# A change to a kernel

A Trainium2 kernel in raw Bass for eight cores. Each change is traced through the code before it is run; then its result is given, and at the end why.

## The inputs

From the reference program:

~~~python
kernel_name = 'mk_recurrent_d1_jaxref_1024_9f5075'
def setup_inputs(seed: int = 0):
    np.random.seed(seed)
    _w = jnp.asarray
    def _L0_attn_setup():
        import jax, jax.numpy as jnp
        import numpy as np
        DECAY_MIN = 0.9
        DECAY_MAX = 0.999
        def _reference_tuple_inner(x, Wq, Wk, Wv, Wo, bo, Wg, bg, decay_param):
            B, L, D = x.shape
            M = Wq.shape[1]
            decay = DECAY_MIN + jax.nn.sigmoid(decay_param) * (DECAY_MAX - DECAY_MIN)
            q = x @ Wq
            k = x @ Wk
            v = x @ Wv
            gates = jax.nn.sigmoid(x @ Wg + bg)[..., 0]
            S0 = jnp.zeros((B, M, M), x.dtype)
            def scan_fn(S, inp):
                q_t, k_t, v_t, g_t = inp
                gk = k_t * g_t[:, None]
                gv = v_t * g_t[:, None]
                S = decay * S + gk[:, :, None] * gv[:, None, :]
                out_t = jnp.einsum('bd,bde->be', q_t, S)
                return (S, out_t)
            S_final, outs = jax.lax.scan(scan_fn, S0, (q.transpose(1, 0, 2), k.transpose(1, 0, 2), v.transpose(1, 0, 2), gates.T))
            outs = outs.transpose(1, 0, 2)
            y = outs @ Wo + bo
            return (y, S_final)
        key = jax.random.key(seed)
        ks = jax.random.split(key, 6)
        B, L, D, M = (8, 4096, 1024, 64)
        s = 0.02
        return {'x': jax.random.normal(ks[0], (B, L, D), jnp.float32), 'Wq': jax.random.normal(ks[1], (D, M), jnp.float32) * s, 'Wk': jax.random.normal(ks[2], (D, M), jnp.float32) * s, 'Wv': jax.random.normal(ks[3], (D, M), jnp.float32) * s, 'Wo': jax.random.normal(ks[4], (M, D), jnp.float32) * s, 'bo': jnp.zeros((D,), jnp.float32), 'Wg': jax.random.normal(ks[5], (D, 1), jnp.float32) * s, 'bg': jnp.zeros((1,), jnp.float32), 'decay_param': jnp.full((1,), 0.5, jnp.float32)}
    _L0_attn_in = _L0_attn_setup()
    def _L0_ffn_setup():
        import jax, jax.numpy as jnp
        import numpy as np
        DIM = 1024
        HIDDEN = 3072
        SCALE = 1.0 / 127.0
        def _dequant(w_int, dtype):
            return w_int.astype(dtype) * jnp.asarray(SCALE, dtype)
        key = jax.random.key(seed)
        k_x, k_g, k_u, k_d = jax.random.split(key, 4)
        x = jax.random.normal(k_x, (4, 2048, DIM), dtype=jnp.float32)
        w_gate = jax.random.randint(k_g, (HIDDEN, DIM), -127, 128, dtype=jnp.int32)
        w_up = jax.random.randint(k_u, (HIDDEN, DIM), -127, 128, dtype=jnp.int32)
        w_down = jax.random.randint(k_d, (DIM, HIDDEN), -127, 128, dtype=jnp.int32)
        return {'x': x, 'w_gate': w_gate, 'w_up': w_up, 'w_down': w_down}
    _L0_ffn_in = _L0_ffn_setup()
    _d = {
        "L0_attn_x": _L0_attn_in["x"],
        "L0_attn_Wq": _L0_attn_in["Wq"],
        "L0_attn_Wk": _L0_attn_in["Wk"],
        "L0_attn_Wv": _L0_attn_in["Wv"],
        "L0_attn_Wo": _L0_attn_in["Wo"],
        "L0_attn_bo": _L0_attn_in["bo"],
        "L0_attn_Wg": _L0_attn_in["Wg"],
        "L0_attn_bg": _L0_attn_in["bg"],
        "L0_attn_decay_param": _L0_attn_in["decay_param"],
        "L0_ffn_w_gate": _L0_ffn_in["w_gate"],
        "L0_ffn_w_up": _L0_ffn_in["w_up"],
        "L0_ffn_w_down": _L0_ffn_in["w_down"],
    }
    _x0 = _d["L0_attn_x"]
    _d["L0_attn_x"] = jax.random.normal(jax.random.fold_in(jax.random.key(seed), 1), (4, 4096, 1024), dtype=_x0.dtype)
    del _x0
    return _d
~~~

## The kernel

This version passes the check below. Parts that the changes do not touch are left out, as marked.

~~~python
import numpy as np
import ml_dtypes
from contextlib import ExitStack
import concourse.bass as bass
import concourse.mybir as mybir
from concourse.bass_utils import run_bass_kernel_spmd
F32 = mybir.dt.float32
F16 = mybir.dt.float16
BF16 = mybir.dt.bfloat16
I32 = mybir.dt.int32
AF = mybir.ActivationFunctionType
OP = mybir.AluOpType
D = 1024
M = 64
H = 3072
N = 2048
NH = N // 2
NCH = N // 128
HCH = NCH // 2
NDC = D // 128
NHC = H // 128
WC = 194
NXS = 4
NGU = 5
NPAIR = NHC // 2
NCST = 64 + 192 + 4 + NCH + 2
QS = float(np.float32(1.0 / 127.0))
EPS = 1e-5
DECAY_MIN, DECAY_MAX = 0.9, 0.999
SIDE = ("tr", "cw", "kvg", "qkT", "px", "S0", "score", "recur")
PLAIN = [(0, 0), (1, 0), (0, 1), (1, 1)]
def stage_order():
    order = [("x_load", i) for i in range(NXS)]
    order += [("decay_0", 0), ("stats", 0), ("stats", 1), ("norm", 0), ("gu_load", 0),
              ("stats", 2), ("norm", 1), ("tr", 0), ("wa_load", 0),
              ("stats", 3), ("norm", 2), ("gu_load", 1), ("tr", 1), ("norm", 3),
              ("tr", 2), ("tr", 3), ("decay_1", 0)]
    order += [("x_load", i) for i in range(4, 8)]
    order += [("plain", 0), ("stats", 4), ("gu_load", 2), ("norm", 4), ("h", 0),
              ("stats", 5), ("gu_load", 3), ("norm", 5), ("stats", 6)]
    order += [("plain", 1), ("tr", 4), ("kvg", 0), ("norm", 6), ("h", 1), ("stats", 7),
              ("tr", 5), ("kvg", 1), ("norm", 7), ("tr", 6), ("kvg", 2),
              ("gu_load", 4), ("tr", 7), ("kvg", 3)]
    order += [("plain", 2), ("TS_0", 1), ("h", 2), ("kvg", 4), ("px_load", 0)]
    order += [("plain", 3), ("h", 3), ("TS_1", 1), ("kvg", 5), ("decay_2", 0)]
    slots = [[] for _ in range(4 * NPAIR)]
    slots[4] = [("kvg", 6), ("px_load", 1), ("cw", 0)]
    slots[5] = [("kvg", 7)]
    slots[7] = [("gates_0", 0)]
    slots[9] = [("gates_1", 0)]
    slots[12] = [("kvs_v", 0)]
    slots[16] = [("kvs_k", 0)]
    for i in range(16):
        slots[5 + 2 * i].append(("px_sq", i))
        slots[7 + 2 * i].append(("px", i))
        if i % 2 == 1 and i // 2 + 2 < 8:
            slots[7 + 2 * i].append(("px_load", i // 2 + 2))
    for c in range(HCH):
        slots[10 + 2 * c].append(("qkT", c))
    slots[38] += [("px_gates_0", 0)]
    slots[40] += [("px_gates_1", 0)]
    slots[41] += [("px_gates_2", 0)]
    slots[43] += [("S0", 0)]
    slots[44] += [("res_load", 0), ("res_load", 1)]
    for k in range(5):
        slots[43 + k] += [("score", k), ("mask", k)]
        if k > 0:
            slots[43 + k].append(("recur", k - 1))
    for pos in range(4, 4 * NPAIR):
        order.append(("win", pos))
        order += [("wd_load", n) for n in range(NHC) if 6 + n * 3 // 2 == pos]
        order += slots[pos]
    order += [("x_load", 8 + i) for i in range(NXS)]
    between = [[("recur", 4)], [("norm", 8), ("stats", 9), ("recur", 5), ("tr", 8)],
               [("norm", 10), ("x_load", 14), ("stats", 11), ("recur", 6), ("tr", 10)],
               [("norm", 12), ("stats", 13), ("recur", 7), ("tr", 12)],
               [("norm", 14), ("stats", 15), ("tr", 14), ("kvg", 9)],
               [("kvg", 11), ("kvg", 12), ("TS_0", 12)], [("kvg", 14), ("TS_1", 12)], [("qkT", 8)]]
    behind = [[("score", 5), ("mask", 5), ("stats", 8)],
              [("norm", 9), ("x_load", 12), ("x_load", 13), ("stats", 10), ("score", 6), ("mask", 6), ("tr", 9)],
              [("norm", 11), ("x_load", 15), ("stats", 12), ("score", 7), ("mask", 7), ("tr", 11)],
              [("norm", 13), ("stats", 14), ("tr", 13), ("kvg", 8)],
              [("norm", 15), ("tr", 15), ("kvg", 10)], [("kvg", 13)], [("kvg", 15)], [("qkT", 9)]]
    for i in range(HCH):
        if i >= 2:
            order.append(("res_load", i))
        order.append(("down_0", i))
        if i > 0:
            order.append(("final_1", i - 1))
        order += between[i] + [("down_1", i), ("final_0", i)] + behind[i]
    order.append(("final_1", HCH - 1))
    slots = [[] for _ in range(4 * NPAIR)]
    for c in range(2, HCH):
        slots[c].append(("qkT", 8 + c))
    slots[2].append(("gates_0", 1))
    slots[4].append(("gates_1", 1))
    slots[6].append(("kvs_v", 1))
    slots[7].append(("kvs_k", 1))
    for k in range(HCH):
        slots[12 + 3 * k] += [("score", 8 + k), ("mask", 8 + k)]
        slots[14 + 3 * k] += [("recur", 8 + k)]
    for pos in range(4 * NPAIR):
        order += [("win", 4 * NPAIR + pos)] + slots[pos]
    for i in range(HCH):
        order += [("res_load", 8 + i), ("down_0", 8 + i)]
        if i > 0:
            order.append(("final_1", 7 + i))
        order += [("down_1", 8 + i), ("final_0", 8 + i)]
    order.append(("final_1", 15))
    return order
def build_nc():
    nc = bass.Bass("TRN2", target_bir_lowering=False)
    xpfm = nc.dram_tensor("xpfm", [8, 128, NDC * 256], F32, kind="ExternalInput").ap()
    xtm = nc.dram_tensor("xtm", [N, D], F32, kind="ExternalInput").ap()
    wall = nc.dram_tensor("wall", [128, NDC * WC], F32, kind="ExternalInput").ap()
    wob = nc.dram_tensor("wob", [M + 1, D], F32, kind="ExternalInput").ap()
    wgu = nc.dram_tensor("wgu", [NHC, 128, 2048], I32, kind="ExternalInput").ap()
    wdt = nc.dram_tensor("wdt", [NHC, 128, 1024], I32, kind="ExternalInput").ap()
    cst = nc.dram_tensor("cst", [128, NCST], F32, kind="ExternalInput").ap()
    out = nc.dram_tensor("out", [N, D], F32, kind="ExternalOutput").ap()
    order = stage_order()
    with ExitStack() as stack:
        E_ = stack.enter_context
        sb = lambda name, shape, dt: E_(nc.sbuf_tensor(name, shape, dt))
        xnT = sb("xnT", [128, NDC * NH], F16)
        wd = sb("wd", [128, NHC * 1024], BF16)
        hT = sb("hT", [128, NHC * NH], BF16)
        gu = [sb(f"gu{i}", [128, 2048], F16) for i in range(NGU)]
        xs = [sb(f"xs{i}", [128, D], F32) for i in range(NXS)]
        xnt = [sb(f"xnt{i}", [128, D], F16) for i in range(2)]
        xpsq = [sb(f"xpsq{i}", [128, NDC * 128], BF16) for i in range(2)]
        S_w = [sb(f"S_w{i}", [128, 1024], F16) for i in range(4)]
        m5 = [sb(f"m5_{i}", [128, 512], F32) for i in range(2)]
        wa = sb("wa", [128, NDC * WC], BF16)
# ... lines 135 to 174 left out
        bank = [E_(nc.psum_tensor(f"bank{i}", [128, 512], F32)) for i in range(8)]
        W_A, W_B, W_D = bank[4:6], bank[0:2], bank[2:4]
        sem = lambda name: E_(nc.semaphore(name))
        ld_const = sem("ld_const")
        ld_wa = sem("ld_wa")
        ld_wo = sem("ld_wo")
        ld_x = [sem(f"ld_x{i}") for i in range(NXS)]
        ld_xp = [sem(f"ld_xp{i}") for i in range(2)]
        ld_gate = [sem(f"ld_gate{i}") for i in range(NGU)]
        ld_up = [sem(f"ld_up{i}") for i in range(NGU)]
        ld_wd = sem("ld_wd")
        ld_res = [sem(f"ld_res{i}") for i in range(2)]
# ... lines 187 to 200 left out
        pe_m4 = sem("pe_m4")
        pe_m5 = sem("pe_m5")
        pe_m6 = sem("pe_m6")
        pe_m7 = sem("pe_m7")
        pe_down = sem("pe_down")
        pe_wo = sem("pe_wo")
        act_norm = sem("act_norm")
        act_xnT = sem("act_xnT")
        act_qkT = sem("act_qkT")
# ... lines 210 to 234 left out
        dve_T = sem("dve_T")
        dve_S = sem("dve_S")
        dve_add = sem("dve_add")
        dve_h = sem("dve_h")
# ... lines 239 to 246 left out
        def xnT_by_act(i):
            return i % 4 == 0
        def xnT_done(i):
            if xnT_by_act(i):
                return act_xnT, sum(xnT_by_act(j) for j in range(i + 1))
            return dve_xnT, sum(not xnT_by_act(j) for j in range(i + 1))
        def read_out(stage, i):
            if stage == "tr":
                return xnT_done(i)
            sem_of = {"cw": dve_cw, "kvg": dve_kvg, "qkT": act_qkT, "px": dve_px, "S0": dve_S0,
                      "score": dve_mask, "recur": dve_state}
            return sem_of[stage], i + 1
        side_bank, side_free, at = {}, {}, [None, None]
        for n, unit in enumerate(u for u in order if u[0] in SIDE and not (u[0] == "tr" and u[1] < 4)):
            side_bank[unit] = bank[6 + n % 2]
            if at[n % 2]:
                side_free[unit] = read_out(*at[n % 2])
            at[n % 2] = unit
        for i in range(4):
            side_bank["tr", i] = bank[2 + i]
        def gu_loads(idx):
            return 16 * (idx // NGU + 1)
        def hcols(hc, n0, n):
            return slice(hc * NH + n0, hc * NH + n0 + n)
        block = stack.enter_context(nc.Block())
        @block.tensor
        def _(pe):
            def plain(k):
                hc, nh = PLAIN[k]
                buf = gu[hc % NGU]
                gate, up = bank[2 * (k % 3)], bank[2 * (k % 3) + 1]
                if nh == 0:
                    pe.wait_ge(ld_gate[hc % NGU], gu_loads(hc))
                if hc == 0:
                    pe.wait_ge(*xnT_done(nh * 4))
# ... lines 282 to 290 left out
                if nh == 0:
                    pe.wait_ge(ld_up[hc % NGU], gu_loads(hc))
                for dc in range(NDC):
                    mm = pe.matmul(out=up[:], lhsT=buf[:, 1024 + dc * 128:1024 + (dc + 1) * 128],
                                   rhs=xnT[:, dc * NH + nh * 512:dc * NH + nh * 512 + 512],
                                   start=(dc == 0), stop=(dc == NDC - 1))
                mm.then_inc(pe_up, 1)
            def product(out, weight, moving, start):
                for d in range(4):
                    mm = pe.matmul(out=out[:], lhsT=weight(d), rhs=moving(d), start=(start and d == 0),
                                   stop=(d == 3), skip_group_check=True)
                return mm
            def win(k):
                g, q = k // 4, k % 4
                w, half, first = g - 1, g // NPAIR, g in (1, NPAIR)
                buf = [gu[(2 * g + i) % NGU] for i in range(2)]
                A = lambda m, r, c: lambda d: buf[r - 1][:, m * 1024 + (4 * c - 4 + d) * 128:
                                                         m * 1024 + (4 * c - 3 + d) * 128]
                B = lambda r, c: lambda d: xnT[:, (4 * r - 4 + d) * NH + (c - 1) * 512:
                                               (4 * r - 4 + d) * NH + c * 512]
                S = lambda i, m: lambda d: S_w[i - 1][:, m * 512 + d * 128:m * 512 + (d + 1) * 128]
                T = lambda i: lambda d: T_w[i - 1][:, d * 512:(d + 1) * 512]
                if q == 0:
                    if first:
                        pe.wait_ge(ld_gate[2 * g % NGU], gu_loads(2 * g))
                        pe.wait_ge(ld_up[2 * g % NGU], gu_loads(2 * g))
                    if g == NPAIR:
                        pe.wait_ge(dve_sg, 15)
                    else:
                        pe.wait_ge(act_silu, 4 * g)
                    product(W_A[0], A(0, 1, 1), B(1, 1), True).then_inc(pe_m1, 1)
                    if first:
                        pe.wait_ge(dve_S, 4 * w + 1)
                    product(W_D[0], S(1, 0), T(1), True).then_inc(pe_m5, 1)
                    if g == NPAIR:
                        pe.wait_ge(dve_sg, 16)
                    else:
                        pe.wait_ge(dve_h, 4 * g)
                    product(W_A[1], A(1, 1, 1), B(1, 1), True).then_inc(pe_m1, 1)
                    product(W_D[1], S(1, 1), T(1), True).then_inc(pe_m5, 1)
                elif q == 1:
                    if first:
                        pe.wait_ge(dve_S, 4 * w + 2)
                    pe.wait_ge(act_seed, 4 * w + 1)
                    product(W_A[0], S(2, 0), T(2), False).then_inc(pe_m6, 1)
                    product(W_B[0], A(0, 1, 2), B(2, 1), False).then_inc(pe_m2, 1)
                    pe.wait_ge(act_seed, 4 * w + 3)
                    product(W_A[1], S(2, 1), T(2), False).then_inc(pe_m6, 1)
                    product(W_B[1], A(1, 1, 2), B(2, 1), False).then_inc(pe_m2, 1)
                elif q == 2:
                    if first:
                        pe.wait_ge(dve_S, 4 * w + 4)
                    pe.wait_ge(dve_add, 4 * w + 1)
                    product(W_A[0], S(3, 0), T(3), False).then_inc(pe_m7, 1)
                    product(W_D[0], S(4, 0), B(2, 2), False).then_inc(pe_m3, 1)
                    pe.wait_ge(dve_add, 4 * w + 2)
                    product(W_A[1], S(3, 1), T(3), False).then_inc(pe_m7, 1)
                else:
                    if first:
                        pe.wait_ge(dve_T, 4 * half + 4)
                    pe.wait_ge(dve_add, 4 * w + 3)
                    product(W_A[0], A(0, 2, 2), T(4), False).then_inc(pe_m4, 1)
                    product(W_D[1], S(4, 1), B(2, 2), False).then_inc(pe_m3, 1)
                    pe.wait_ge(dve_add, 4 * w + 4)
                    product(W_A[1], A(1, 2, 2), T(4), False).then_inc(pe_m4, 1)
            def down(i, dh):
                for hc in range(NHC):
                    if i % 8 == 0 and dh == 0 and hc == NHC - 2:
                        pe.wait_ge(dve_h, (i // 8 + 1) * 4 * NPAIR)
                    mm = pe.matmul(out=bank[2 * (i % 2) + dh][:],
                                   lhsT=hT[:, hcols(hc, (i % 8) * 128, 128)],
                                   rhs=wd[:, hc * 1024 + dh * 512:hc * 1024 + dh * 512 + 512],
                                   start=(hc == 0), stop=(hc == NHC - 1))
                mm.then_inc(pe_down, 1)
            def down_0(i):
                if i == 0:
                    pe.wait_ge(ld_wd, 16 * NHC)
                if i % 8 >= 2:
                    pe.wait_ge(act_final, 2 * (i - 2) + 2)
                down(i, 0)
            def down_1(i):
                if i == 0:
                    pe.wait_ge(ld_wo, 16)
                if i % 8 >= 1:
                    pe.wait_ge(dve_sg, 2 * i)
                pe.wait_ge(dve_state, i + 1)
                for dh in range(2):
                    mm = pe.matmul(out=bank[4 + dh][:], lhsT=outsa[:, (i % 8) * 128:(i % 8 + 1) * 128],
                                   rhs=wo[:, dh * 512:(dh + 1) * 512], start=True, stop=True)
                mm.then_inc(pe_wo, 1)
                down(i, 1)
            pe.wait_ge(ld_const, 16)
            for stage, i in order:
                ps = side_bank.get((stage, i))
                if (stage, i) in side_free:
                    pe.wait_ge(*side_free[stage, i])
                if stage == "tr":
                    pe.wait_ge(act_norm, i + 1)
                    for dc in range(NDC):
                        mm = pe.transpose(out=ps.bitcast(F16)[:, dc * 128:(dc + 1) * 128],
                                          in_=xnt[i % 2][:, dc * 128:(dc + 1) * 128],
                                          identity=id16)
                    mm.then_inc(pe_tr, 1)
                elif stage == "cw":
                    pe.wait_ge(ld_wa, 16)
                    for dc in range(NDC):
                        mm = pe.matmul(out=ps[:, 0:129], lhsT=mean_w,
                                       rhs=wa[:, dc * WC:dc * WC + 129],
                                       start=(dc == 0), stop=(dc == NDC - 1))
                    mm.then_inc(pe_cw, 1)
                elif stage == "kvg":
                    pe.wait_ge(*xnT_done(i))
                    for dc in range(NDC):
                        c0 = dc * NH + (i % 8) * 128
                        mm = pe.matmul(out=ps[:, 0:WC], lhsT=xnT[:, c0:c0 + 128],
                                       rhs=wa[:, dc * WC:(dc + 1) * WC],
                                       start=(dc == 0), stop=(dc == NDC - 1))
                    mm.then_inc(pe_kvg, 1)
                elif stage == "qkT":
                    c = i % 8
                    pe.wait_ge(dve_kvg, i + 1)
                    pe.transpose(out=ps.bitcast(BF16)[0:M, 0:128], in_=qtk[:, c * 64:(c + 1) * 64],
                                 identity=idb)
                    pe.transpose(out=ps.bitcast(BF16)[0:M, 128:256],
                                 in_=kv[:, c * 128:c * 128 + 64],
                                 identity=idb).then_inc(pe_qkT, 1)
                elif stage == "px":
                    t, c0 = i // 2, i % 2 * 1024
                    if i % 2 == 0:
                        pe.wait_ge(ld_xp[t % 2], 16 * (t // 2 + 1))
                    for dc in range(NDC):
                        pe.matmul(out=ps[:, 0:130], lhsT=xp[t % 2][:, c0 + dc * 128:c0 + (dc + 1) * 128],
# ... lines 423 to 443 left out
                elif stage == "recur":
# ... lines 445 to 448 left out
                    if i == 0:
                        pe.wait_ge(dve_S0, 1)
                    else:
                        pe.wait_ge(dve_state, i)
                    v_c = kvs[:, c * 128 + 64:(c + 1) * 128]
# ... lines 454 to 456 left out
                    pe.matmul(out=ps[0:M, 128:192], lhsT=kvs[:, c * 128:c * 128 + 64], rhs=v_c,
                              start=True, stop=True).then_inc(pe_recur, 1)
                elif stage == "plain":
                    plain(i)
                elif stage == "win":
                    win(i)
                elif stage == "down_0":
                    down_0(i)
                elif stage == "down_1":
                    down_1(i)
        @block.vector
        def _(v):
            def B_blk(r, c):
                return bass.AP(xnT, (4 * r - 4) * NH + (c - 1) * 512, [[NDC * NH, 128], [NH, 4], [1, 512]])
            def A_blk(g, r, c):
                return bass.AP(gu[(2 * g + r - 1) % NGU], (4 * c - 4) * 128,
                               [[2048, 128], [1024, 2], [1, 512]])
            def wait_weights(g, r):
                idx = 2 * g + r - 1
                v.wait_ge(ld_gate[idx % NGU], gu_loads(idx))
                v.wait_ge(ld_up[idx % NGU], gu_loads(idx))
            def S1(g):
                wait_weights(g, 2)
                v.tensor_tensor(out=S_w[0][:], in0=A_blk(g, 2, 1), in1=A_blk(g, 2, 2),
                                op=OP.add).then_inc(dve_S, 1)
            def S2(g):
                wait_weights(g, 1)
                v.wait_ge(dve_S, 4 * (g - 1) + 1)
                v.tensor_tensor(out=S_w[1][:], in0=S_w[0][:], in1=A_blk(g, 1, 1),
                                op=OP.subtract).then_inc(dve_S, 1)
            def S3(g):
                v.tensor_tensor(out=S_w[2][:], in0=A_blk(g, 1, 1), in1=A_blk(g, 2, 1),
                                op=OP.subtract).then_inc(dve_S, 1)
            def S4(g):
                v.wait_ge(dve_S, 4 * (g - 1) + 2)
                v.tensor_tensor(out=S_w[3][:], in0=A_blk(g, 1, 2), in1=S_w[1][:],
                                op=OP.subtract).then_inc(dve_S, 1)
            def h_of(g, r, c, up, silu):
                v.scalar_tensor_tensor(out=hT[:, hcols((2 * g + r - 1) % NHC, (c - 1) * 512, 512)],
                                       in0=up, scalar=QS, in1=silu, op0=OP.mult,
                                       op1=OP.mult).then_inc(dve_h, 1)
            v.memset(econst[:], float(np.exp(-1.0)))
            v.memset(outsa[M:M + 1, :], 1.0)
            v.memset(mhalf[:], -0.5).then_inc(dve_const, 1)
            for stage, i in order:
                ps = side_bank.get((stage, i))
                if stage == "stats":
                    v.wait_ge(ld_x[i % NXS], 16 * (i // NXS + 1))
                    v.bn_stats(out=bst[i % 2][:, 0:6], in_=xs[i % NXS][:, 0:512])
                    v.bn_stats(out=bst[i % 2][:, 6:12],
                               in_=xs[i % NXS][:, 512:1024]).then_inc(dve_bst, 1)
                    v.wait_ge(dve_bst, i + 1)
                    v.bn_aggr(out=mv[:, 2 * i:2 * i + 2], in_=bst[i % 2][:]).then_inc(dve_mv, 1)
                    v.wait_ge(dve_mv, i + 1)
                    v.tensor_scalar(out=ve[:, i:i + 1], in0=mv[:, 2 * i + 1:2 * i + 2], scalar1=EPS,
                                    scalar2=None, op0=OP.add).then_inc(dve_ve, 1)
                elif stage == "norm":
                    v.wait_ge(pool_rs, i + 1)
                    v.scalar_tensor_tensor(out=nb[:, i:i + 1], in0=mv[:, 2 * i:2 * i + 1], scalar=-1.0,
                                           in1=rs[:, i:i + 1], op0=OP.mult,
                                           op1=OP.mult).then_inc(dve_nb, 1)
                elif stage == "tr" and not xnT_by_act(i):
                    v.wait_ge(pe_tr, i + 1)
                    v.tensor_copy(out=bass.AP(xnT, (i % 8) * 128, [[NDC * NH, 128], [NH, NDC], [1, 128]]),
                                  in_=ps.bitcast(F16)[:]).then_inc(dve_xnT, 1)
                elif stage == "decay_1":
                    v.wait_ge(pool_dec, 1)
                    v.tensor_scalar(out=dtmp[1][:], in0=dtmp[0][:], scalar1=1.0, scalar2=None,
# ... lines 525 to 531 left out
                elif stage == "cw":
                    v.wait_ge(pe_cw, 1)
                    v.tensor_copy(out=cwn[:], in_=ps[:, 0:129]).then_inc(dve_cw, 1)
                elif stage == "kvg":
                    c = i % 8
                    if i == 0:
# ... lines 538 to 561 left out
                elif stage in ("kvs_v", "kvs_k"):
                    half_of = lambda t, c0: bass.AP(t, c0, [[HCH * 128, 128], [128, HCH], [1, 64]])
                    per_token = lambda t: bass.AP(t, 8 * i, [[NCH, 128], [1, HCH], [0, 64]])
                    if stage == "kvs_v":
                        v.wait_ge(dve_gate, 3 * i + 3)
                        v.tensor_tensor(out=half_of(kvs, 64), in0=half_of(kv, 64), in1=per_token(g8),
                                        op=OP.mult)
                    else:
                        v.tensor_tensor(out=half_of(kvs, 0), in0=half_of(kv, 0), in1=per_token(gw8),
                                        op=OP.mult).then_inc(dve_kvs, 1)
# ... lines 572 to 598 left out
                elif stage == "px_gates_1":
# ... lines 600 to 603 left out
                    v.tensor_scalar(out=t16[0][:], in0=t16[3][:], scalar1=bgb, scalar2=None,
                                    op0=OP.add).then_inc(dve_pzn, 1)
                elif stage == "px_gates_2":
                    v.wait_ge(pool_pe, 1)
                    v.wait_ge(pool_pw, 2)
# ... lines 609 to 651 left out
                elif stage == "TS_0":
# ... lines 653 to 657 left out
                    v.tensor_tensor(out=T_w[0], in0=B_blk(1, 2), in1=B_blk(1, 1),
                                    op=OP.subtract).then_inc(dve_T, 1)
                    S1(i)
                    v.wait_ge(dve_T, 4 * half + 1)
                    v.tensor_tensor(out=T_w[1], in0=B_blk(2, 2), in1=T_w[0],
                                    op=OP.subtract).then_inc(dve_T, 1)
                    S2(i)
                elif stage == "TS_1":
                    half = i // NPAIR
                    v.tensor_tensor(out=T_w[2], in0=B_blk(2, 2), in1=B_blk(1, 2),
                                    op=OP.subtract).then_inc(dve_T, 1)
                    S3(i)
                    S4(i)
                    v.wait_ge(dve_T, 4 * half + 2)
                    v.tensor_tensor(out=T_w[3], in0=B_blk(2, 1), in1=T_w[1],
                                    op=OP.subtract).then_inc(dve_T, 1)
                elif stage == "win":
                    g, q = i // 4, i % 4
                    w = g - 1
                    following = g % NPAIR != NPAIR - 1
                    if q == 1:
                        if following:
                            v.wait_ge(pe_m5, 2 * w + 2)
                            S1(g + 1)
                        for m in range(2):
                            v.wait_ge(act_seed, 4 * w + 2 * m + 2)
                            v.wait_ge(pe_m6, 2 * w + m + 1)
                            v.tensor_tensor(out=W_D[m][:], in0=W_A[m][:], in1=m5[m][:],
                                            op=OP.add).then_inc(dve_add, 1)
                        if following:
                            S2(g + 1)
                        v.wait_ge(act_silu, 4 * g + 1)
                        v.wait_ge(pe_m2, 2 * w + 2)
                        h_of(g, 1, 1, W_B[1][:], sg[0])
                    elif q == 2:
                        for m in range(2):
                            v.wait_ge(pe_m7, 2 * w + m + 1)
                            v.tensor_tensor(out=m5[m][:], in0=W_A[m][:], in1=m5[m][:],
                                            op=OP.add).then_inc(dve_add, 1)
                        if following:
                            S3(g + 1)
                    elif q == 3:
                        v.wait_ge(act_silu, 4 * g + 2)
                        v.wait_ge(dve_add, 4 * w + 4)
                        h_of(g, 2, 2, m5[1][:], sg[1])
                        v.wait_ge(act_silu, 4 * g + 3)
                        v.wait_ge(pe_m3, 2 * w + 2)
                        h_of(g, 1, 2, W_D[1][:], sg[2])
                        v.wait_ge(act_silu, 4 * g + 4)
                        v.wait_ge(pe_m4, 2 * w + 2)
                        h_of(g, 2, 1, W_A[1][:], sg[0])
                        if following:
                            S4(g + 1)
                elif stage in ("final_0", "final_1"):
                    dh = int(stage == "final_1")
                    cols = slice(dh * 512, (dh + 1) * 512)
                    v.wait_ge(act_final, 2 * i + dh + 1)
                    if dh == 0:
                        v.wait_ge(pe_wo, i + 1)
                        v.wait_ge(ld_res[i % 2], 16 * (i // 2 + 1))
                    v.tensor_tensor(out=gf[:, cols], in0=gf[:, cols], in1=bank[4 + dh][:],
                                    op=OP.mult).then_inc(dve_sg, 1)
                    v.wait_ge(dve_sg, 2 * i + dh + 1)
                    v.tensor_tensor(out=xr[i % 2][:, cols], in0=gf[:, cols],
                                    in1=xr[i % 2][:, cols], op=OP.add).then_inc(dve_res, 1)
        @block.scalar
        def _(s):
            s.dma_start(out=con[:], in_=cst).then_inc(ld_const, 16)
            s.wait_ge(dve_const, 1)
            s.activation(out=tscr[:], in_=mhalf[:], func=AF.Silu)
            for stage, i in order:
                ps = side_bank.get((stage, i))
                if stage == "norm":
                    s.wait_ge(dve_nb, i + 1)
                    if i >= 2:
                        s.wait_ge(pe_tr, i - 1)
                    s.activation(out=xnt[i % 2][:], in_=xs[i % NXS][:], func=AF.Identity,
                                 scale=rs[:, i:i + 1], bias=nb[:, i:i + 1]).then_inc(act_norm, 1)
                elif stage == "tr" and xnT_by_act(i):
                    s.wait_ge(pe_tr, i + 1)
                    s.activation(out=bass.AP(xnT, (i % 8) * 128, [[NDC * NH, 128], [NH, NDC], [1, 128]]),
# ... lines 739 to 744 left out
                elif stage == "px_sq":
# ... lines 746 to 750 left out
                    s.activation(out=xpsq[i % 2][:], in_=xp[t % 2][:, i % 2 * 1024:i % 2 * 1024 + 1024],
                                 func=AF.Square).then_inc(act_pxsq, 1)
                elif stage == "plain":
                    s.wait_ge(pe_gate, i + 1)
                    if i >= 2:
# ... lines 756 to 758 left out
                elif stage == "win":
                    g, q = i // 4, i % 4
                    w = g - 1
                    if q == 0:
                        for m in range(2):
                            s.wait_ge(pe_m1, 2 * w + m + 1)
                            s.activation(out=W_B[m][:], in_=W_A[m][:],
                                         func=AF.Copy).then_inc(act_seed, 1)
                            s.wait_ge(pe_m5, 2 * w + m + 1)
                            s.activation(out=m5[m][:], in_=W_D[m][:],
                                         func=AF.Copy).then_inc(act_seed, 1)
# ... lines 770 to 773 left out
                    elif q == 2:
# ... lines 775 to 778 left out
                        s.activation(out=sg[2], in_=W_D[0][:], func=AF.Silu,
                                     scale=QS).then_inc(act_silu, 1)
                    else:
                        s.wait_ge(pe_m4, 2 * w + 1)
                        s.activation(out=sg[0], in_=W_A[0][:], func=AF.Silu,
                                     scale=QS).then_inc(act_silu, 1)
                elif stage in ("final_0", "final_1"):
                    dh = int(stage == "final_1")
                    s.wait_ge(pe_down, 2 * i + dh + 1)
                    if i >= 1:
                        s.wait_ge(dve_res, 2 * i + dh - 1)
                    s.activation(out=gf[:, dh * 512:(dh + 1) * 512],
                                 in_=bank[2 * (i % 2) + dh][:], func=AF.Silu,
                                 scale=QS).then_inc(act_final, 1)
        @block.gpsimd
        def _(g):
            def load_gu(idx):
                buf, hc = gu[idx % NGU], idx % NHC
                g.dma_start(out=buf[:, 0:1024],
                            in_=wgu[hc][:, 0:1024]).then_inc(ld_gate[idx % NGU], 16)
                g.dma_start(out=buf[:, 1024:2048],
                            in_=wgu[hc][:, 1024:2048]).then_inc(ld_up[idx % NGU], 16)
            for stage, i in order:
                if stage == "gu_load":
                    load_gu(i)
                elif stage == "wa_load":
                    g.dma_start(out=wa[:], in_=wall).then_inc(ld_wa, 16)
                elif stage == "decay_0":
                    g.wait_ge(ld_const, 16)
                    g.wait_ge(dve_const, 1)
                    g.tensor_tensor(out=dtmp[0][:], in0=econst[:], in1=decb,
                                    op=OP.pow).then_inc(pool_dec, 1)
                elif stage == "decay_1":
                    g.wait_ge(dve_dcy, 3)
                    g.tensor_tensor(out=pw[:, 0:4], in0=bass.AP(dcy, 0, [[1, 128], [0, 4]]),
                                    in1=pexp[:, 0:4], op=OP.pow).then_inc(pool_pw, 1)
                elif stage == "decay_2":
                    g.tensor_tensor(out=pw[:, 4:4 + NCH], in0=bass.AP(dcy, 0, [[1, 128], [0, NCH]]),
                                    in1=pexp[:, 4:4 + NCH], op=OP.pow).then_inc(pool_pw, 1)
                elif stage == "stats":
                    g.wait_ge(dve_ve, i + 1)
                    g.tensor_tensor(out=rs[:, i:i + 1], in0=ve[:, i:i + 1], in1=mhalf[:],
                                    op=OP.pow).then_inc(pool_rs, 1)
                elif stage == "gates_0":
                    g.wait_ge(dve_zn, i + 1)
# ... lines 824 to 839 left out
                elif stage == "wd_load":
                    if i == 0:
                        g.dma_start(out=wo[:], in_=wob).then_inc(ld_wo, 16)
                    g.dma_start(out=wd[:, i * 1024:(i + 1) * 1024], in_=wdt[i]).then_inc(ld_wd, 16)
                elif stage == "plain" and i >= 2:
                    g.wait_ge(pe_up, i + 1)
                    load_gu(i + 3)
                elif stage == "win":
                    pair, w = i // 4, i // 4 - 1
                    if i % 4 == 1 and 2 * pair + 5 < 2 * NHC:
                        g.wait_ge(pe_m2, 2 * w + 2)
                        g.wait_ge(dve_S, 4 * w + 4)
                        load_gu(2 * pair + 5)
                    elif i % 4 == 3 and 2 * pair + 6 < 2 * NHC:
                        g.wait_ge(pe_m4, 2 * w + 2)
                        load_gu(2 * pair + 6)
        @block.sync
        def _(y):
            for stage, i in order:
                if stage == "x_load":
                    if 8 <= i < 12:
                        y.wait_ge((pe_m5, pe_m6, pe_m7, pe_m4)[i - 8], 2 * (NPAIR - 1))
                    elif i >= NXS:
                        y.wait_ge(act_norm, 4 if i < 8 else i - NXS + 1)
                    y.dma_start(out=xs[i % NXS][:],
                                in_=xtm[i * 128:(i + 1) * 128, :]).then_inc(ld_x[i % NXS], 16)
                elif stage == "res_load":
                    if i == 0:
                        y.wait_ge(pe_px, NCH)
                        y.wait_ge(act_pxsq, NCH)
                    if i >= 2:
                        y.wait_ge(st_out[i % 2], 32 * (i // 2))
                    y.dma_start(out=xr[i % 2][:],
                                in_=xtm[i * 128:(i + 1) * 128, :]).then_inc(ld_res[i % 2], 16)
                elif stage in ("final_0", "final_1"):
                    dh = int(stage == "final_1")
                    cols = slice(dh * 512, (dh + 1) * 512)
                    y.wait_ge(dve_res, 2 * i + dh + 1)
                    y.dma_start(out=out[i * 128:(i + 1) * 128, cols],
                                in_=xr[i % 2][:, cols]).then_inc(st_out[i % 2], 16)
            y.wait_ge(st_out[0], 32 * 8)
            y.wait_ge(st_out[1], 32 * 8)
    return nc
_CACHE = {}
def _get_nc():
    if "nc" not in _CACHE:
        nc = build_nc()
        nc.finalize()
        _CACHE["nc"] = nc
    return _CACHE["nc"]
def make_in_maps(L0_attn_x, L0_attn_Wq, L0_attn_Wk, L0_attn_Wv, L0_attn_Wo,
# ... lines 891 to 933 left out
    for core in range(8):
        b, hf = core // 2, core % 2
        xs = np.ascontiguousarray(x[b, hf * N:(hf + 1) * N, :])
        if hf == 1:
            xp = np.ascontiguousarray(
                x[b, 0:N, :].T.reshape(NDC, 128, 8, 2, 128).transpose(2, 1, 3, 0, 4)
                .reshape(8, 128, NDC * 256))
        else:
            xp = np.zeros((8, 128, NDC * 256), f32)
        in_maps.append({
# ... lines 944 to 957 left out
    for core in range(8):
# ... lines 959 to 962 left out
~~~

## The check

Each version is built for the chip and then run in the instruction-level simulator with its race detector on. The run must end, and the outputs must be finite and agree with the reference within bounds. A version can fail by a data race, a semaphore race, a deadlock, NaN or inf, wrong values, a read of memory that it has not written, or a refusal by the build. The simulator fills memory that was never written with NaN and refuses most reads of bytes that still belong to an earlier tile.

## Change 1, to the kernel above

~~~diff
--- before.py
+++ after.py
@@ -31,16 +31,15 @@
 PLAIN = [(0, 0), (1, 0), (0, 1), (1, 1)]
 def stage_order():
     order = [("x_load", i) for i in range(NXS)]
-    order += [("decay_0", 0), ("stats", 0), ("stats", 1), ("norm", 0), ("gu_load", 0),
-              ("stats", 2), ("norm", 1), ("tr", 0), ("wa_load", 0),
-              ("stats", 3), ("norm", 2), ("gu_load", 1), ("tr", 1), ("norm", 3),
-              ("tr", 2), ("tr", 3), ("decay_1", 0)]
-    order += [("x_load", i) for i in range(4, 8)]
-    order += [("plain", 0), ("stats", 4), ("gu_load", 2), ("norm", 4), ("h", 0),
+    order += [("decay_0", 0), ("gu_load", 0), ("stats", 0), ("wa_load", 0), ("stats", 1), ("norm", 0),
+              ("x_load", 4), ("gu_load", 1), ("stats", 2), ("norm", 1), ("x_load", 5), ("tr", 0),
+              ("stats", 3), ("norm", 2), ("x_load", 6), ("tr", 1), ("norm", 3), ("x_load", 7),
+              ("decay_1", 0), ("tr", 2), ("tr", 3), ("gu_load", 2)]
+    order += [("kvg", 0), ("plain", 0), ("stats", 4), ("norm", 4), ("h", 0),
               ("stats", 5), ("gu_load", 3), ("norm", 5), ("stats", 6)]
-    order += [("plain", 1), ("tr", 4), ("kvg", 0), ("norm", 6), ("h", 1), ("stats", 7),
-              ("tr", 5), ("kvg", 1), ("norm", 7), ("tr", 6), ("kvg", 2),
-              ("gu_load", 4), ("tr", 7), ("kvg", 3)]
+    order += [("plain", 1), ("tr", 4), ("kvg", 1), ("norm", 6), ("h", 1), ("stats", 7),
+              ("tr", 5), ("kvg", 2), ("norm", 7), ("tr", 6), ("kvg", 3),
+              ("gu_load", 4), ("tr", 7)]
     order += [("plain", 2), ("TS_0", 1), ("h", 2), ("kvg", 4), ("px_load", 0)]
     order += [("plain", 3), ("h", 3), ("TS_1", 1), ("kvg", 5), ("decay_2", 0)]
     slots = [[] for _ in range(4 * NPAIR)]
@@ -59,7 +58,7 @@
         slots[10 + 2 * c].append(("qkT", c))
     slots[38] += [("px_gates_0", 0)]
     slots[40] += [("px_gates_1", 0)]
-    slots[41] += [("px_gates_2", 0)]
+    slots[42] += [("px_gates_2", 0)]
     slots[43] += [("S0", 0)]
     slots[44] += [("res_load", 0), ("res_load", 1)]
     for k in range(5):
@@ -311,16 +310,12 @@
                 S = lambda i, m: lambda d: S_w[i - 1][:, m * 512 + d * 128:m * 512 + (d + 1) * 128]
                 T = lambda i: lambda d: T_w[i - 1][:, d * 512:(d + 1) * 512]
                 if q == 0:
-                    if first:
-                        pe.wait_ge(ld_gate[2 * g % NGU], gu_loads(2 * g))
-                        pe.wait_ge(ld_up[2 * g % NGU], gu_loads(2 * g))
+                    pe.wait_ge(dve_S, 4 * w + 1)
                     if g == NPAIR:
                         pe.wait_ge(dve_sg, 15)
                     else:
                         pe.wait_ge(act_silu, 4 * g)
                     product(W_A[0], A(0, 1, 1), B(1, 1), True).then_inc(pe_m1, 1)
-                    if first:
-                        pe.wait_ge(dve_S, 4 * w + 1)
                     product(W_D[0], S(1, 0), T(1), True).then_inc(pe_m5, 1)
                     if g == NPAIR:
                         pe.wait_ge(dve_sg, 16)
@@ -329,8 +324,7 @@
                     product(W_A[1], A(1, 1, 1), B(1, 1), True).then_inc(pe_m1, 1)
                     product(W_D[1], S(1, 1), T(1), True).then_inc(pe_m5, 1)
                 elif q == 1:
-                    if first:
-                        pe.wait_ge(dve_S, 4 * w + 2)
+                    pe.wait_ge(dve_S, 4 * w + 2)
                     pe.wait_ge(act_seed, 4 * w + 1)
                     product(W_A[0], S(2, 0), T(2), False).then_inc(pe_m6, 1)
                     product(W_B[0], A(0, 1, 2), B(2, 1), False).then_inc(pe_m2, 1)
@@ -392,13 +386,14 @@
                                           identity=id16)
                     mm.then_inc(pe_tr, 1)
                 elif stage == "cw":
-                    pe.wait_ge(ld_wa, 16)
                     for dc in range(NDC):
                         mm = pe.matmul(out=ps[:, 0:129], lhsT=mean_w,
                                        rhs=wa[:, dc * WC:dc * WC + 129],
                                        start=(dc == 0), stop=(dc == NDC - 1))
                     mm.then_inc(pe_cw, 1)
                 elif stage == "kvg":
+                    if i == 0:
+                        pe.wait_ge(ld_wa, 16)
                     pe.wait_ge(*xnT_done(i))
                     for dc in range(NDC):
                         c0 = dc * NH + (i % 8) * 128
@@ -476,11 +471,11 @@
                 v.wait_ge(ld_gate[idx % NGU], gu_loads(idx))
                 v.wait_ge(ld_up[idx % NGU], gu_loads(idx))
             def S1(g):
+                wait_weights(g, 1)
                 wait_weights(g, 2)
                 v.tensor_tensor(out=S_w[0][:], in0=A_blk(g, 2, 1), in1=A_blk(g, 2, 2),
                                 op=OP.add).then_inc(dve_S, 1)
             def S2(g):
-                wait_weights(g, 1)
                 v.wait_ge(dve_S, 4 * (g - 1) + 1)
                 v.tensor_tensor(out=S_w[1][:], in0=S_w[0][:], in1=A_blk(g, 1, 1),
                                 op=OP.subtract).then_inc(dve_S, 1)
@@ -676,16 +671,11 @@
                     w = g - 1
                     following = g % NPAIR != NPAIR - 1
                     if q == 1:
-                        if following:
-                            v.wait_ge(pe_m5, 2 * w + 2)
-                            S1(g + 1)
                         for m in range(2):
                             v.wait_ge(act_seed, 4 * w + 2 * m + 2)
                             v.wait_ge(pe_m6, 2 * w + m + 1)
                             v.tensor_tensor(out=W_D[m][:], in0=W_A[m][:], in1=m5[m][:],
                                             op=OP.add).then_inc(dve_add, 1)
-                        if following:
-                            S2(g + 1)
                         v.wait_ge(act_silu, 4 * g + 1)
                         v.wait_ge(pe_m2, 2 * w + 2)
                         h_of(g, 1, 1, W_B[1][:], sg[0])
@@ -694,12 +684,13 @@
                             v.wait_ge(pe_m7, 2 * w + m + 1)
                             v.tensor_tensor(out=m5[m][:], in0=W_A[m][:], in1=m5[m][:],
                                             op=OP.add).then_inc(dve_add, 1)
-                        if following:
-                            S3(g + 1)
                     elif q == 3:
                         v.wait_ge(act_silu, 4 * g + 2)
                         v.wait_ge(dve_add, 4 * w + 4)
                         h_of(g, 2, 2, m5[1][:], sg[1])
+                        if following:
+                            v.wait_ge(pe_m5, 2 * w + 2)
+                            S1(g + 1)
                         v.wait_ge(act_silu, 4 * g + 3)
                         v.wait_ge(pe_m3, 2 * w + 2)
                         h_of(g, 1, 2, W_D[1][:], sg[2])
@@ -707,6 +698,8 @@
                         v.wait_ge(pe_m4, 2 * w + 2)
                         h_of(g, 2, 1, W_A[1][:], sg[0])
                         if following:
+                            S2(g + 1)
+                            S3(g + 1)
                             S4(g + 1)
                 elif stage in ("final_0", "final_1"):
                     dh = int(stage == "final_1")
@@ -800,6 +793,8 @@
                             in_=wgu[hc][:, 1024:2048]).then_inc(ld_up[idx % NGU], 16)
             for stage, i in order:
                 if stage == "gu_load":
+                    if i == 0:
+                        g.wait_ge(ld_x[0], 16)
                     load_gu(i)
                 elif stage == "wa_load":
                     g.dma_start(out=wa[:], in_=wall).then_inc(ld_wa, 16)
@@ -860,7 +855,7 @@
                     if 8 <= i < 12:
                         y.wait_ge((pe_m5, pe_m6, pe_m7, pe_m4)[i - 8], 2 * (NPAIR - 1))
                     elif i >= NXS:
-                        y.wait_ge(act_norm, 4 if i < 8 else i - NXS + 1)
+                        y.wait_ge(act_norm, i - NXS + 1)
                     y.dma_start(out=xs[i % NXS][:],
                                 in_=xtm[i * 128:(i + 1) * 128, :]).then_inc(ld_x[i % NXS], 16)
                 elif stage == "res_load":
~~~

### Trace

1. The diff, hunk by hunk.
 - `stage_order`, head: gu_load 0/1/2, wa_load, x_load 4..7 and decay_1 move. kvg 0 goes before plain 0, and kvg 1..3 shift.
 - Slots: px_gates_2 goes from 41 to 42.
 - PE `win` q0: the ld_gate/ld_up waits go; `dve_S >= 4w+1` becomes unconditional and first. q1: `dve_S >= 4w+2` becomes unconditional.
 - PE `cw` loses `ld_wa`; `kvg` gains it at i == 0.
 - DVE S1 waits for both weight tiles, and S2 loses its weight wait.
 - DVE `win`: S1(g+1) moves from q1 to q3, S2 from q1 to the end of q3, S3 from q2 to the end of q3.
 - Pool: gu_load 0 waits `ld_x[0] >= 16`.
 - SP: x_load 4..7 wait `act_norm >= i-3` instead of 4.

2. Startup order per queue.
 - Pool: decay_0, gu_load 0, stats 0, wa_load, stats 1, gu_load 1, stats 2, stats 3, decay_1, gu_load 2.
 - DVE: stats 0, stats 1, norm 0, stats 2, norm 1, stats 3, norm 2, tr 1, norm 3, decay_1, tr 2, tr 3, kvg 0.
 - PE: tr 0..3, kvg 0, plain 0.
 - ACT: norm 0, norm 1, tr 0, norm 2 (pe_tr 1), norm 3 (pe_tr 2).
 - Pool decay_1 waits `dve_dcy >= 3`. DVE decay_1 comes after norm 3, which needs pool_rs 4 from Pool stats 3, ahead of Pool decay_1. There is no cycle in the printed lines; lines 525 to 531 are left out.

3. Can `ld_x[0] >= 16` on Pool be met by a second load? x_load 4 also increments ld_x[0]. It waits act_norm 1, which needs dve_nb 1, then pool_rs 1, which Pool issues after gu_load 0 and its wait. The increments 17..32 cannot come before the wait has passed.

4. x_load 4..7 overwriting xs[0..3] earlier. For i=4 the wait is act_norm 1: norm 0's ACT read of xs[0] is complete. The DVE reads are the two bn_stats of stats 0. dve_bst 1 comes with the second, then dve_mv, dve_ve, pool_rs, dve_nb, act_norm. i=7 waits act_norm 4 and has the same chain. Stats 1's `ld_x[1] >= 16` is met before x_load 5 can issue, since x_load 5 waits act_norm 2. x_load 12 still waits 9.

5. Side banks. The SIDE sequence was tr4, kvg0, tr5, kvg1, tr6, kvg2, tr7, kvg3, kvg4. It is now kvg0, tr4, kvg1, tr5, kvg2, tr6, kvg3, tr7, kvg4.
 - kvg0 is bank 6, tr4 bank 7, kvg1 bank 6 after `dve_kvg >= 1`, tr5 bank 7 after xnT_done(4). kvg4 is bank 6 after dve_kvg 4, and kvg5 is bank 7 after xnT_done(7).
 - The first eight units still number eight, so later parity is unchanged. Both PE and the readers take `ps` from the same map.
 - tr 0..3 use banks 2..5, and plain 0 uses banks 0 and 1, so kvg 0 meets none of them.

6. Data for kvg 0: wa arrives under `ld_wa >= 16`, and xnT chunk 0 under act_xnT 1. DVE's kvg 0 block is partly left out. It follows DVE tr 3, and PE kvg 0 needs only tr 0..3 and ld_wa, so neither queue blocks the other. Does `cw` still see wa? It sits in slot 4, behind kvg 0 on PE, whose wait covers it.

7. Weights for PE q0. A(0,1,1) reads gu[2g%5] and previously had its own DMA wait on first windows. Now `dve_S >= 4w+1` is S1(g), issued after DVE waited for tiles 2g and 2g+1, gate and up.
 - g=1, w=0: dve_S 1 from TS_0, tiles 2 and 3.
 - g=6: dve_S 21, tiles 12 and 13.
 - g=12, w=11: dve_S 45 from TS_0 12. g=11 has following false, so S(2..11) give 4·11 = 44 in all and S1(12) is the 45th.
 - g=23: dve_S 89, with total 92.
 S2 without its weight wait follows S1(g) and still waits for its count.

8. RAW for S_w in ordinary windows. q1's S(2,m) has dve_S 4w+2. q2's S(3,·) and S(4,0) wait explicitly only on first windows. What covers g=6? `dve_add >= 4w+1` comes from the add in DVE q1 of g, behind S3(g) and S4(g) at the end of q3 of g-1. The Trainium skill's DVE page says DVE is strict FIFO, and that the next op starts once the pipe empties, yet warns that this is not a visibility fence for a directly following op. Here is the add between S4 and the semaphore: its own completion increments, and the intervening waits do not matter since the reader is PE, which starts after a whole later instruction has completed. S4 had exactly this position before the change, and S3 is now one instruction ahead of it, with more instructions before the signal. The order holds.

9. WAR for S_w, writes for g+1 at q3 of g.
 - S_w[0]: wait pe_m5 2w+2 was kept beside S1. DVE's own S2(g) read is done: S4(g) waited dve_S 4w+2, S2(g)'s increment.
 - S_w[1]: both adds in q1 waited pe_m6 up to 2w+2. S4(g)'s read precedes those.
 - S_w[2]: q2 waited pe_m7 2w+2.
 - S_w[3]: q3 waited pe_m3 2w+2.
 S2 waits dve_S 4g+1, and S4 waits 4g+2, so S4's read of S_w[1] is fenced even with S3 between.

10. Waits that left q1 with the S1 block: pe_m5 2w+2 stood ahead of the adds that write W_D[m]. Does the write of W_D[0] or W_D[1] now race PE or ACT? m=0 waits act_seed 4w+2, ACT's read of W_D[0], itself after pe_m5 2w+1. m=1 waits act_seed 4w+4, after pe_m5 2w+2. The m5[m] read is covered by the same values.

11. gu tiles overwritten. load 2g+5 goes into gu[2g%5] after pe_m2 2w+2 and dve_S 4w+4: all S(g) reads and m1/m2 are over. load 2g+6 goes into gu[(2g+1)%5] after pe_m4 2w+2, with dve_S 4w+4 already passed by Pool. Later S(g+1) reads touch tiles 2g+2 and 2g+3, whose replacements 2g+7 and 2g+8 are issued only in window g+1 behind dve_S 4g+4.

12. Deadlock in the windows. S1(g+1) needs tile 2g+2 (Pool q3 of g-2) and 2g+3 (Pool q1 of g-1). For g=1 these are 4 (gu_load 4) and 5 (plain 2); for g=2, 6 (plain 3) and 7 (q1 of g=1). S1 also needs pe_m5 from PE q0 of g, already past. S2(g+1) follows pe_m3 and pe_m4 of g, and PE's q3 needs only dve_add 4w+3 and 4w+4 from DVE q2 and, on first windows, dve_T 4*half+4 from TS_1. PE q0 of g+1 waits for S1(g+1), which does not need PE g+1. At g=12, TS_0 12 on DVE needs xnT of the second half, produced before PE window 48. Its opening waits are left out but unchanged.

13. px_gates_2 at 42 instead of 41 still precedes S0 at 43. It is not a SIDE unit, and px_gates_1 stays at 40. Part of its code is left out.

14. Weighing. Every removed wait has a printed substitute. The riskiest new access is PE reading A(0,1,1) with no DMA wait of its own; `wait_weights(g, 1)` inside S1 with PE's `dve_S >= 4w+1` closes it. Next is S_w[2] in q2, closed by `dve_add >= 4w+1`. The remaining doubt lies in the unseen kvg and decay_1 lines. The forecast is that the version passes.

Verdict before the run: it passes the check (chance of passing: 89 in 100).

### Result

The version passed the check. It also gave the right result on a Trainium2 chip.

## Why change 1 passed

A near version failed with a data race:

~~~text
RaceCondition: Single-core race (core 0)
READ(wa) without proper synchronization with prior op WRITE(wa) that updates ld_wa to 16, but this READ only waited on ld_wa >= 0. The prior op is SDMA packets on SWDGE queue 0 (qPoolDynamic) engines 0,1,2,3,4,5,6,7,8,9,10,11,12,13,14,15 (#2 on engine 0).
Prior Instruction I-5366 :  PL DMACopy out=[dt.bfloat16@wa_set:[[1552, 128], [1, 1552]]] in=[dt.float32@wall_set:[[1552, 128], [1, 1552]]] queue=qPoolDynamic mode=Copy oob_is_err=True cce_op=AluOpType.bypass single_packet=False ant_dge_precooked=False  update:S[ld_wa]+=16
[cut]
~~~

From that version to this one:

~~~diff
--- before.py
+++ after.py
@@ -311,7 +311,5 @@
                 T = lambda i: lambda d: T_w[i - 1][:, d * 512:(d + 1) * 512]
                 if q == 0:
-                    if first:
-                        pe.wait_ge(ld_gate[2 * g % NGU], gu_loads(2 * g))
-                        pe.wait_ge(ld_up[2 * g % NGU], gu_loads(2 * g))
+                    pe.wait_ge(dve_S, 4 * w + 1)
                     if g == NPAIR:
                         pe.wait_ge(dve_sg, 15)
@@ -319,5 +317,4 @@
                         pe.wait_ge(act_silu, 4 * g)
                     product(W_A[0], A(0, 1, 1), B(1, 1), True).then_inc(pe_m1, 1)
-                    pe.wait_ge(dve_S, 4 * w + 1)
                     product(W_D[0], S(1, 0), T(1), True).then_inc(pe_m5, 1)
                     if g == NPAIR:
@@ -390,5 +387,4 @@
                     mm.then_inc(pe_tr, 1)
                 elif stage == "cw":
-                    pe.wait_ge(ld_wa, 16)
                     for dc in range(NDC):
                         mm = pe.matmul(out=ps[:, 0:129], lhsT=mean_w,
@@ -397,4 +393,6 @@
                     mm.then_inc(pe_cw, 1)
                 elif stage == "kvg":
+                    if i == 0:
+                        pe.wait_ge(ld_wa, 16)
                     pe.wait_ge(*xnT_done(i))
                     for dc in range(NDC):
@@ -474,9 +472,9 @@
                 v.wait_ge(ld_up[idx % NGU], gu_loads(idx))
             def S1(g):
+                wait_weights(g, 1)
                 wait_weights(g, 2)
                 v.tensor_tensor(out=S_w[0][:], in0=A_blk(g, 2, 1), in1=A_blk(g, 2, 2),
                                 op=OP.add).then_inc(dve_S, 1)
             def S2(g):
-                wait_weights(g, 1)
                 v.wait_ge(dve_S, 4 * (g - 1) + 1)
                 v.tensor_tensor(out=S_w[1][:], in0=S_w[0][:], in1=A_blk(g, 1, 1),
~~~

The place most likely to break was `kvg` 0's read of `wa`. The new order puts it on PE ahead of `plain` 0, while `cw` stays in slot 4. The line that keeps it right is `pe.wait_ge(ld_wa, 16)` under `if i == 0:` in `kvg`. PE runs its stream in order, so later `kvg` units and `cw` are covered.

The near version has the same stage order, but its only `ld_wa` wait stood in `cw`, behind `kvg` 0. Its message names the write of `wa` and a read that "only waited on ld_wa >= 0". The reader is not printed; likely it is the `kvg` 0 matmul.

The kernel before the change also waited for `ld_wa` only in `cw`. Likely protection: `kvg` 0 then followed `plain` 1, which waits `ld_gate[1]`. Pool issued `gu_load` 1 after `wa_load`. By the Trainium skill's DMA page, all 16 engines post a SWDGE increment, each strongly ordered behind that engine's earlier writes, so the full count covered `wa`. The reorder removed that cover. The rule that a read must be ordered behind its load, by the load's own semaphore or by other cover, is inferred from the message.

The trace in hindsight. The forecast was right; step 6 decided it, though step 14 ranked `A(0,1,1)` above it. Step 7 is false: "S(2..11) give 4·11 = 44 in all"; those ten give 40, and TS_0 and TS_1 for pair 1 give the other 4. Step 8 is false on S3: "with more instructions before the signal". Three `h_of` calls formerly stood between S3 and S4, so fewer stand there now; the `dve_add` cover still holds. Step 8 also lays "strict FIFO" on the DVE page; those words stand on the TensorE and PSUM pages. Steps 2, 6, 12 and 13 leaned on left-out lines; simulator and chip passes settle those doubts for this version.

To carry over. When a consumer moves earlier in an engine's stream, check that a wait for its own load still precedes it there, including cover that came only from another load's semaphore on the same DMA queue.
